# Two graph-convolution and two graph-attention layers with residual additions

A Trainium2 kernel in raw Bass, and a series of changes to it. Each change is traced through the code, then its result is given.

The kernel sorts edge columns into work items of `G` = 4 columns, each item tied to one 128-node tile, and stores them packed in `work`. For each layer a `linear` phase multiplies node tiles by weights, and an `agg` phase, before `linear` in layers 0 and 1 and after it in layers 2 and 3, gathers source rows of `table` into ring slots, builds selection or softmax weights, multiplies them on the tensor engine and adds the PSUM result into `acc`. Each engine runs its own stream in raw blocks, so semaphores, many counted per item or per tile (`steps`, `evac`, `chain`, `v_ready`, `z_ready` and others), are the only order between engines. Layers 2 and 3 keep a running softmax maximum in `top` and `mT` and rescale `acc` for each item.

## The inputs

The reference program's inputs, by name, type and shape:

~~~text
x: float32 [3125, 768]
src: int32 [50000]
dst: int32 [50000]
L0_gnn_W1: float32 [768, 768]
L0_gnn_b1: float32 [768]
L0_gnn_W2: float32 [768, 768]
L0_gnn_b2: float32 [768]
L1_gnn_W1: float32 [768, 768]
L1_gnn_att_src1: float32 [768]
L1_gnn_att_dst1: float32 [768]
L1_gnn_b1: float32 [768]
L1_gnn_W2: float32 [768, 768]
L1_gnn_att_src2: float32 [768]
L1_gnn_att_dst2: float32 [768]
L1_gnn_b2: float32 [768]
~~~

## The kernel

This version passes the check below. Parts that the changes do not touch are left out, as marked.

~~~python
from contextlib import ExitStack
import concourse.bass as bass
from concourse import mybir
P = 128
ALU = mybir.AluOpType
ACT = mybir.ActivationFunctionType
AX = mybir.AxisListType
F32 = mybir.dt.float32
I32 = mybir.dt.int32
BF16 = mybir.dt.bfloat16
ds = bass.ds
SLOPE = 0.2
EPS = 1e-5
FAR = -1.0e30
G = 4
RING = (3, 3, 4, 4)
OPEN = 1
CH = 9
TBITS = 5
def build(nc, x, src, dst, W1, b1, W2, b2, Wg1, as1, ad1, bg1, Wg2, as2, ad2, bg2, out):
    N, D = x.shape
    E = src.shape[0]
    NT = -(-N // P)
    LAST = N - (NT - 1) * P
    HALF = NT // 2
    KC = D // P
    ROW = D + 4
    ONE, ASRC, EXT = D, D + 1, D + 2
    FULL, REST = E // P, E % P
    COLS = FULL + 1
    EB = -(-(COLS + 2 * G) // P)
    PAD = NT * P - 1
    NOWHERE = COLS + 1
    BIG = EB * P
    WORK = -(-(NT * -(-COLS // G) + 2 * max(RING) + 1) // 512) * 512
    DB = 14
    BATCHES = (COLS + 1) // DB
    XC = 5
    assert 0 < REST and N % P and NT == 2 * HALF + 1 and BATCHES * DB == COLS + 1 and NT < 1 << TBITS
    assert NT % XC == 0 and BATCHES % 2 == 0
    with ExitStack() as ctx:
        def sb(name, shape, dt=F32):
            return ctx.enter_context(nc.sbuf_tensor(name, shape, dt))
        def sem(name):
            return ctx.enter_context(nc.semaphore(name))
        def sems(name, n):
            return [sem(f"{name}_{k}") for k in range(n)]
        table = nc.dram_tensor("table", [NT * P, ROW], F32)
        x1_dram = nc.dram_tensor("x1_dram", [NT * P, D], F32)
        acc = sb("acc", [P, NT, ROW])
        wbuf = sb("wbuf", [P, 2, KC, EXT])
        ring = sb("ring", [P, 3, G, ROW])
        adrow = sb("adrow", [P, NT * P])
        S = sb("S", [P, 3, G, P])
        V = sb("V", [P, G, P])
        T = sb("T", [P, G, P])
        diag = sb("diag", [P, 2, P])
        cand = sb("cand", [P, 4, 4])
        colid_b = sb("colid_b", [P, P], BF16)
        zero_b = sb("zero_b", [P, P], BF16)
        bB = sb("bB", [P, D])
        attB = sb("attB", [P, 2, D])
        work = sb("work", [1, WORK], I32)
        total = sb("total", [1, 1], I32)
        srcI = sb("srcI", [P, EB * P], I32)
# ... lines 66 to 80 left out
        PS = ctx.enter_context(nc.psum_tensor("PS", [P, 8 * 512], F32))
        def banks(k, n=512):
            return PS[:, 512 * k:512 * k + n]
# ... lines 84 to 86 left out
        ybuf = [ring[:, 1, 2 + b, 0:D] for b in range(2)]
        wnat = [ring[:, c // G, c % G, 0:D] for c in range(KC)]
        eint = [ring[:, 2, k, 0:EB * P].bitcast(I32) for k in range(2)]
        eflt = [ring[:, 2, 2 + k, 0:EB * P] for k in range(2)]
# ... lines 91 to 103 left out
        flat = "p a b -> p (a b)"
        Vf, Tf = V[:].rearrange(flat), T[:].rearrange(flat)
        spare = wbuf[:, 0, :, :].rearrange(flat)
        def carve(o, n):
            return spare[:, o:o + n * G].rearrange("p (a b) -> p a b", a=G)
# ... lines 109 to 112 left out
        apart = spare[:, o:o + G * P // 2].bitcast(BF16).rearrange("p (a b) -> p a b", a=G)
        assert o + G * P // 2 <= KC * EXT
        Sf = S[:].rearrange("p r a b -> p (r a b)")
        padded = sem("padded")
# ... lines 117 to 177 left out
        def tile(a, t, n=None):
            v = a[:, ds(t, 1), :] if n is None else a[:, ds(t, 1), 0:n]
            return v.rearrange("p a c -> p (a c)")
        def wide(v):
            return v.rearrange("(o d) -> o d", o=1).broadcast_to([P, D])
        STEPS0 = [G * r for r in RING]
        BANKS = (3, 3, 2, 2)
# ... lines 185 to 190 left out
        def open_up(eng, group):
            for s, n in opened_by[group]:
                eng.sem_inc(s, n)
        def at(l, b, u):
            return l * (HALF + 1 - b) + u
        def at_act(l, b, u):
            return at(max(l - 1, 0), b, u)
        def at_step(l, b, u):
            return at(l - 1, b, u)
        def at_ad(l, b, u):
            return at(l - 2, b, u)
        def rounds(eng, l):
            v = eng.value_load(total[0:1, 0:1], min_val=1, max_val=NT * -(-COLS // G))
            most = -(-NT * -(-COLS // G) // RING[l])
            if RING[l] == 4:
                return eng.snap((v + 3) >> 2).with_bounds(min_val=1, max_val=most)
            return eng.snap(((v + 2) * 21846) >> 16).with_bounds(min_val=1, max_val=most)
        def item(eng, q):
            v = eng.value_load(work[0:1, ds(q, 1)], min_val=0, max_val=((NOWHERE + 1) << TBITS) - 1)
            j = eng.snap(v >> TBITS).with_bounds(min_val=0, max_val=NOWHERE)
            t = eng.snap(v & ((1 << TBITS) - 1)).with_bounds(min_val=0, max_val=NT - 1)
            return j, t
        def pairs(eng, step):
            with eng.Fori(0, HALF) as i:
                for b in range(2):
                    step(b, i, 2 * i + b)
            step(0, HALF, NT - 1)
        block = ctx.enter_context(nc.Block())
        @block.sync
        def _(sp):
# ... lines 221 to 235 left out
            sp.dma_start(acc[0:LAST, NT - 1, 0:D], x[(NT - 1) * P:N, :]).then_inc(x_in[NT // XC - 1], 16)
            sp.wait_ge(wnat_turned, KC)
            for c in range(KC):
                sp.dma_start(wnat[c], W2[c * P:(c + 1) * P, :]).then_inc(wnat_in, 16)
            def store0(b, u, t):
                sp.wait_ge(scaled, t + 1)
                sp.dma_start(tile(tab, t), tile(acc, t)).then_inc(stored[b], 16)
# ... lines 243 to 245 left out
            def store_rows(l):
                def store(b, u, t):
                    sp.wait_ge(post_act[b], OPEN + at_act(l, b, u) + 1)
                    sp.dma_start(tile(tab, t), tile(acc, t)).then_inc(stored[b], 16)
                return store
# ... lines 251 to 257 left out
            def load_x(b, u, t):
                sp.wait_ge(post_dve[b], OPEN + at(1, b, u))
                sp.dma_start(xin[b], tile(x_t, t)).then_inc(xr_in[b], 16)
            def store_x1(b, u, t):
                sp.wait_ge(post_dve[b], OPEN + at(1, b, u) + 1)
                sp.dma_start(tile(x1t, t), tile(acc, t, D)).then_inc(stored[b], 16)
            load_x(0, 0, 0)
            load_x(1, 0, 1)
            with sp.Fori(0, HALF - 1) as i:
                for b in range(2):
                    store_x1(b, i, 2 * i + b)
# ... lines 269 to 285 left out
            def load_x1(b, u, t):
                sp.wait_ge(fin[b], OPEN + u)
                sp.dma_start(xin[b], tile(x1t, t)).then_inc(x1r_in[b], 16)
            def store_out(b, u, t):
                sp.wait_ge(fin[b], OPEN + u + 1)
                sp.dma_start(tile(out_t, t), ybuf[b]).then_inc(out_stored[b], 16)
            load_x1(0, 0, 0)
            load_x1(1, 0, 1)
            with sp.Fori(0, HALF - 1) as i:
                for b in range(2):
                    store_out(b, i, 2 * i + b)
# ... lines 297 to 303 left out
            sp.wait_ge(out_stored[1], OPEN + 16 * HALF)
        @block.gpsimd
        def _(pool):
            nc.gpsimd.memset(eint[0], PAD).then_inc(padded, 1)
            nc.gpsimd.memset(eint[1], 0).then_inc(padded, 1)
            nc.gpsimd.memset(acc[:, NT - 1, :], 0.0).then_inc(padded, 1)
            for a, pattern, m in ((colid[:], [[1, P]], 0), (rowid[:], [[0, 1]], 1), (tbase[:], [[P, NT]], 0),
                                  (colid_b[:], [[1, P]], 0), (iota512, [[1, 512]], 0)):
                nc.gpsimd.iota(a, pattern=pattern, base=0, channel_multiplier=m,
                               allow_small_or_imprecise_dtypes=True).then_inc(consts, 1)
            nc.gpsimd.memset(acc[:, 0:NT - 1, D:ROW], 0.0).then_inc(consts, 1)
            pool.wait_ge(work_ready, 2)
            def gather(l, r, q, j):
                pool.wait_ge(steps[l], G * q + (G if l < 2 else 1))
                nc.gpsimd.tensor_copy(idx[:, r, :], srcI[:, ds(j, G)]).then_inc(staged[l], 1)
                pool.wait_ge(staged[l], q + 1)
                for s in range(G):
                    if l >= 2 and s:
                        pool.wait_ge(steps[l], G * q + s + 1)
                    if l >= 2 or s == 0:
                        nc.gpsimd.sem_inc(idx_seen, 1)
                    nc.gpsimd.indirect_dma_start(
                        out=rows[r][:, s, :], out_offset=None, in_=table[:, :],
                        in_offset=bass.IndirectOffsetOnAxis(ap=idx[:, r, s:s + 1], axis=0),
                    ).then_inc(gathered[l][r], 16)
            for l in range(4):
                k = (0, 1, 3, 4)[l]
                n = rounds(pool, l)
                pool.wait_ge(stored[0], 16 * at(k, 0, HALF) + 16)
                pool.wait_ge(stored[1], 16 * at(k, 1, HALF))
                if l == 0:
                    pool.wait_ge(wnat_turned, 2 * KC)
                for r in range(RING[l]):
                    gather(l, r, r, item(pool, r)[0])
                with pool.Fori(0, n) as i:
                    for r in range(RING[l]):
                        q = RING[l] * (i + 1) + r
                        gather(l, r, q, item(pool, q)[0])
                for r in range(RING[l]):
                    pool.wait_ge(gathered[l][r], 16 * G * n + 16 * G)
                nc.gpsimd.sem_inc(pool_done[l], 1)
        @block.scalar
        def _(act):
            open_up(act, "act")
            def keep_wt(k):
                act.wait_ge(wnat_turned, k + 1)
                l, c = divmod(k, KC)
                nc.scalar.copy(wbuf[:, l, :, P * c:P * c + P],
                               banks(2 * (k % 2), D).rearrange("p (c f) -> p c f", f=P)).then_inc(wt_kept, 1)
            for k in range(KC):
                keep_wt(k)
            act.wait_ge(to_root, 1)
            nc.scalar.activation(dinv[:], lnbias[:], ACT.Sqrt).then_inc(rooted, 1)
            act.wait_ge(to_root, 2)
            nc.scalar.activation(rstd[:], lnscale[:], ACT.Sqrt).then_inc(rooted, 1)
            for k in range(KC, 2 * KC):
                keep_wt(k)
            act.wait_ge(ln_ready, 1)
            def scale0(b, u, t):
                nc.scalar.activation(tile(acc, t, D), tile(acc, t, D), ACT.Relu, bias=lnbias[:, ds(t, 1)],
                                     scale=lnscale[:, ds(t, 1)]).then_inc(scaled, 1)
            pairs(act, scale0)
            def far(l, r, u, q, first=False):
                act.wait_ge(local[l], q + 1)
                if not first:
                    act.wait_ge(v_ready[l], q)
                for s in range(G):
                    last = nc.scalar.activation(apart[:, s, :], colid[:], ACT.Square, scale=-1.0,
                                                bias=dloc[:, r, s:s + 1])
                last.then_inc(squared[l], 1)
                act.wait_ge(squared[l], q + 1)
                act.wait_ge(gathered[l][r], 16 * G * u + 16 * G)
                if not first:
                    act.wait_ge(chain[l], CH * q - CH + 1)
                    act.wait_ge(u_ready[l], q)
                for s in range(G):
                    last = nc.scalar.activation(V[:, s, :], apart[:, s, :], ACT.Identity, scale=FAR,
                                                bias=rows[r][:, s, ASRC:ASRC + 1])
                last.then_inc(v_ready[l], 1)
            def weigh(l, r, q):
                act.wait_ge(chain[l], CH * q + CH)
                act.wait_ge(steps[l], G * q + G)
                nc.scalar.activation(sel[r].rearrange(flat), logits[r % 2].rearrange(flat), ACT.Exp).then_inc(p_ready[l], 1)
                nc.scalar.activation(cand[:, r, 3:4], cand[:, r, 2:3], ACT.Exp).then_inc(alpha_ready[l], 1)
            def agg(l):
                if l < 2:
                    return
                def keep_ad(b, u, t):
                    act.wait_ge(ad_wide[b], OPEN + at_ad(l, b, u) + 1)
                    nc.scalar.copy(adrow[:, ds(t * P, P)], banks(6 + b, P)).then_inc(ad_kept[b], 1)
                pairs(act, keep_ad)
                n = rounds(act, l)
                far(l, 0, 0, 0, first=True)
                far(l, 1, 0, 1)
                weigh(l, 0, 0)
                far(l, 2, 0, 2)
                weigh(l, 1, 1)
                with act.Fori(0, n) as i:
                    for r in range(4):
                        far(l, (r + 3) % 4, i + (r + 3) // 4, 4 * i + r + 3)
                        weigh(l, (r + 2) % 4, 4 * i + r + 2)
            def linear(l):
                def z_stage(b, u, t):
                    if l == 3:
                        act.wait_ge(z_pre[b], u + 1)
                    act.wait_ge(turned[b], OPEN + at(l, b, u))
                    if l < 2:
                        ins = nc.scalar.copy(zst[b], tile(acc, t, D))
                    elif l == 2:
                        ins = nc.scalar.activation(zst[b], tile(acc, t, D), ACT.Relu, bias=lnbias[:, ds(t, 1)],
                                                   scale=lnscale[:, ds(t, 1)])
                    else:
                        ins = nc.scalar.activation(zst[b], ybuf[b], ACT.Relu)
                    ins.then_inc(z_ready[b], 1)
                def keep_zT(b, u, t):
                    act.wait_ge(turned[b], OPEN + at(l, b, u) + 1)
                    act.wait_ge(multiplied[b], OPEN + at(l, b, u))
                    nc.scalar.copy(zT[b], banks(4 + 2 * b, D)).then_inc(zT_ready[b], 1)
                def post(b, u, t):
                    if l == 0:
                        act.wait_ge(post_dve[b], OPEN + at(0, b, u) + 1)
                        nc.scalar.activation(tile(acc, t, D), ybuf[b], ACT.Relu,
                                             scale=dinv[:, ds(t, 1)]).then_inc(post_act[b], 1)
                    elif l >= 2:
                        act.wait_ge(post_dve[b], OPEN + at(l, b, u) + 1)
                        nc.scalar.copy(tile(acc, t, D), banks(2 * b, D)).then_inc(post_act[b], 1)
# ... lines 430 to 440 left out
                keep_zT(0, 0, 0)
                with act.Fori(0, HALF - 1) as i:
                    for b in range(2):
                        keep_zT(1 - b, i + b, 2 * i + b + 1)
                        z_stage(b, i + 1, 2 * i + b + 2)
                        post(b, i, 2 * i + b)
                keep_zT(1, HALF - 1, NT - 2)
                z_stage(0, HALF, NT - 1)
# ... lines 449 to 464 left out
        def _(dve):
            count = [0]
            def done(ins):
                count[0] += 1
                ins.then_inc(prep, 1)
                dve.wait_ge(prep, count[0])
# ... lines 471 to 495 left out
            done(vec.tensor_copy(dhi, eint[0]))
            done(vec.tensor_scalar(wl[:, 8:9], rowid[:], float(P), None, ALU.mult))
            done(vec.tensor_scalar(wl[:, 9:10], rowid[:], float(P), float(P - 1), ALU.mult, ALU.add))
            dve.wait_ge(spans_wide, 2)
            cov, tmp = Vf[:, 0:COLS], Tf[:, 0:COLS]
            done(vec.tensor_scalar(tmp, banks(3, COLS), wl[:, 8:9], None, ALU.is_ge))
            done(vec.scalar_tensor_tensor(out=cov, in0=banks(2, COLS), scalar=wl[:, 9:10], in1=tmp,
                                          op0=ALU.is_le, op1=ALU.mult))
            done(vec.scalar_tensor_tensor(out=tmp, in0=iota512[:, 0:COLS], scalar=1.0, in1=cov, op0=ALU.add, op1=ALU.mult))
            done(vec.tensor_reduce(wl[:, 10:11], tmp, AX.X, ALU.max))
            done(vec.scalar_tensor_tensor(out=tmp, in0=iota512[:, 0:COLS], scalar=-float(BIG), in1=cov, op0=ALU.add, op1=ALU.mult))
            done(vec.tensor_reduce(wl[:, 11:12], tmp, AX.X, ALU.min))
            done(vec.tensor_scalar(wl[:, 11:12], wl[:, 11:12], float(BIG), None, ALU.add))
            done(vec.tensor_tensor(wl[:, 12:13], wl[:, 10:11], wl[:, 11:12], ALU.subtract))
            done(vec.tensor_scalar(wl[:, 12:13], wl[:, 12:13], float(G - 1), 0.0, ALU.add, ALU.max))
            done(vec.tensor_copy(wli[:, 0:1], wl[:, 12:13]))
            done(vec.tensor_scalar(wli[:, 1:2], wli[:, 0:1], G.bit_length() - 1, None, ALU.logical_shift_right))
# ... lines 513 to 517 left out
            shift = float(1 << TBITS)
            done(vec.scalar_tensor_tensor(out=wl[:, 17:18], in0=wl[:, 14:15], scalar=-float(G), in1=wl[:, 11:12], op0=ALU.mult, op1=ALU.add))
            done(vec.tensor_scalar(wl[:, 17:18], wl[:, 17:18], -float(NOWHERE), shift, ALU.add, ALU.mult))
            done(vec.tensor_tensor(wl[:, 17:18], wl[:, 17:18], rowid[:], ALU.add))
            done(vec.memset(wl[:, 18:19], G * shift))
            for c in range(WORK // 512):
                if c:
                    dve.wait_ge(items_kept, c)
                q = Sf[:, 0:512]
                done(vec.tensor_scalar(q, iota512, 512.0 * c, None, ALU.add))
                done(vec.tensor_scalar(Tf, q, wl[:, 14:15], None, ALU.is_ge))
                done(vec.scalar_tensor_tensor(out=Vf, in0=q, scalar=wl[:, 16:17], in1=Tf, op0=ALU.is_lt, op1=ALU.mult))
                vec.tensor_tensor(Sf[:, 512:1024], Vf, q, ALU.mult).then_inc(cover_ready, 1)
                dve.wait_ge(items_ready, c + 1)
                vec.tensor_scalar(work[:, 512 * c:512 * c + 512], PS[0:1, 5 * 512:6 * 512], NOWHERE * shift, None,
                                  ALU.add).then_inc(items_kept, 1)
            def hot(b, u, j):
                dve.wait_ge(hots_used[b], OPEN + u)
                vec.tensor_tensor(hot_lo[b], dlo[:, ds(j, DB)].unsqueeze(2).broadcast_to([P, DB, P]),
                                  colid_b[:].unsqueeze(1).broadcast_to([P, DB, P]), ALU.is_equal)
                vec.tensor_tensor(hot_hi[b][:, :, 0:NT], dhi[:, ds(j, DB)].unsqueeze(2).broadcast_to([P, DB, NT]),
                                  colid_b[:, 0:NT].unsqueeze(1).broadcast_to([P, DB, NT]), ALU.is_equal).then_inc(hots[b], 1)
            with dve.Fori(0, BATCHES // 2) as i:
                for b in range(2):
                    hot(b, i, (2 * i + b) * DB)
            dve.wait_ge(degrees, 1)
            vec.tensor_scalar(lnbias[:], banks(6, NT), 1.0, None, ALU.add).then_inc(to_root, 1)
            def stats(t):
                for h in range(2):
                    ins = vec.bn_stats(bn[:, ds(t, 1), h, :].rearrange("p a c -> p (a c)"),
                                       acc[:, ds(t, 1), h * (D // 2):(h + 1) * (D // 2)].rearrange("p a c -> p (a c)"))
                return ins
            def aggregate():
                for t in range(NT):
                    ins = vec.bn_aggr(mv[:, t, :], bn[:, t, :, :].rearrange("p a c -> p (a c)"))
                done(ins)
                vec.tensor_scalar(lnscale[:], mv[:, :, 1], EPS, None, ALU.add).then_inc(to_root, 1)
            for k in range(NT // XC):
                dve.wait_ge(x_in[k], 16 if k < NT // XC - 1 else 32)
                for t in range(XC * k, XC * k + XC):
                    ins = stats(t)
            done(ins)
            aggregate()
            dve.wait_ge(rooted, 1)
            done(vec.reciprocal(dinv[:], dinv[:]))
            dve.wait_ge(rooted, 2)
            done(vec.reciprocal(rstd[:], rstd[:]))
            done(vec.tensor_tensor(lnscale[:], rstd[:], dinv[:], ALU.mult))
            vec.scalar_tensor_tensor(out=lnbias[:], in0=mv[:, :, 0], scalar=-1.0, in1=lnscale[:],
                                     op0=ALU.mult, op1=ALU.mult).then_inc(ln_ready, 1)
            def place(l, r, j, t):
                vec.tensor_scalar(dloc[:, r, :], dstF[:, ds(j, G)], tbase[:, ds(t, 1)], None,
                                  ALU.subtract).then_inc(local[l], 1)
            def select(l, r, q):
                place(l, r, *item(dve, q))
                dve.wait_ge(steps[l], G * q + G)
                dve.wait_ge(local[l], q + 1)
                for s in range(G):
                    ins = vec.tensor_scalar(S[:, r, s, :], colid[:], dloc[:, r, s:s + 1], None, ALU.is_equal)
                ins.then_inc(masked[l], 1)
            def raise_max(l, r, q, t):
                k = CH * q
                a = cand[:, r, :]
                T = logits[r % 2]
                Tf = T.rearrange(flat)
                dve.wait_ge(v_ready[l], q + 1)
                dve.wait_ge(p_ready[l], q + 1)
                vec.tensor_tensor(T, V[:], adrow[:, ds(t * P, P)].unsqueeze(1).broadcast_to([P, G, P]),
                                  ALU.add).then_inc(chain[l], 1)
                dve.wait_ge(u_ready[l], q + 1)
                vec.tensor_reduce(a[:, 0:1], banks(4 + r % 2), AX.X, ALU.max).then_inc(chain[l], 1)
                dve.wait_ge(chain[l], k + 2)
                vec.scalar_tensor_tensor(out=top[:, ds(t, 1)], in0=a[:, 0:1], scalar=adT[:, ds(t, 1)], in1=top[:, ds(t, 1)],
                                         op0=ALU.add, op1=ALU.max).then_inc(chain[l], 1)
                dve.wait_ge(chain[l], k + 3)
                vec.scalar_tensor_tensor(out=a[:, 1:2], in0=top[:, ds(t, 1)], scalar=SLOPE, in1=top[:, ds(t, 1)],
                                         op0=ALU.mult, op1=ALU.max).then_inc(chain[l], 1)
                dve.wait_ge(chain[l], k + 4)
                vec.tensor_scalar(diag[:, r % 2, :], ident[:], a[:, 1:2], None, ALU.mult).then_inc(chain[l], 1)
                vec.tensor_tensor(a[:, 2:3], mT[:, ds(t, 1)], a[:, 1:2], ALU.subtract).then_inc(chain[l], 1)
                vec.scalar_tensor_tensor(out=Tf, in0=Tf, scalar=SLOPE, in1=Tf, op0=ALU.mult, op1=ALU.max).then_inc(chain[l], 1)
                dve.wait_ge(chain[l], k + 6)
                vec.tensor_scalar(mT[:, ds(t, 1)], a[:, 1:2], 1.0, None, ALU.mult).then_inc(chain[l], 1)
            def less_max(l, r, q):
                dve.wait_ge(chain[l], CH * q + 8)
                dve.wait_ge(m_wide[l], q + 1)
                vec.tensor_tensor(logits[r % 2], logits[r % 2], banks(6 + r % 2, P).unsqueeze(1).broadcast_to([P, G, P]),
                                  ALU.subtract).then_inc(chain[l], 1)
            def evacuate(l, r, q, t):
                b = BANKS[l]
                dve.wait_ge(steps[l], STEPS0[l] + G * q + G)
                dve.wait_ge(evac[l], q + b)
                if l < 2:
                    ins = vec.tensor_tensor(tile(acc, t, D), tile(acc, t, D), banks(2 * (r % b), D), ALU.add)
                else:
                    dve.wait_ge(alpha_ready[l], q + 1)
                    ins = vec.scalar_tensor_tensor(out=tile(acc, t, EXT), in0=tile(acc, t, EXT), scalar=cand[:, r, 3:4],
                                                   in1=banks(2 * (r % b), EXT), op0=ALU.mult, op1=ALU.add)
                ins.then_inc(evac[l], 1)
            def agg(l):
                k = (0, 1, 3, 4)[l]
                if l >= 2:
                    def ad_to_diag(b, u, t):
                        dve.wait_ge(ad_wide[b], OPEN + at_ad(l, b, u))
                        vec.tensor_scalar(diag[:, b, :], ident[:], adT[:, ds(t, 1)], None, ALU.mult).then_inc(ad_diag[b], 1)
                    pairs(dve, ad_to_diag)
                    dve.wait_ge(ad_kept[0], OPEN + at_ad(l, 0, HALF) + 1)
                    dve.wait_ge(ad_kept[1], OPEN + at_ad(l, 1, HALF))
                dve.wait_ge(stored[0], 16 * at(k, 0, HALF) + 16)
                dve.wait_ge(stored[1], 16 * at(k, 1, HALF))
                n = rounds(dve, l)
                if l < 2:
                    select(l, 0, 0)
                    select(l, 1, 1)
                    with dve.Fori(0, n) as i:
                        for r in range(3):
                            select(l, (r + 2) % 3, 3 * i + r + 2)
                            evacuate(l, r, 3 * i + r, item(dve, 3 * i + r)[1])
                else:
                    for r in range(4):
                        place(l, r, *item(dve, r))
                    for r in range(3):
                        raise_max(l, r, r, item(dve, r)[1])
                        less_max(l, r, r)
                    place(l, 0, *item(dve, 4))
                    with dve.Fori(0, n) as i:
                        tiles = {0: item(dve, 4 * i)[1]}
                        for r in range(4):
                            q = 4 * i + r
                            evacuate(l, r, q, tiles[r])
                            if r < 2:
                                tiles[r + 3] = item(dve, q + 3)[1]
                            raise_max(l, (r + 3) % 4, q + 3, tiles[r + 3])
                            j, tiles[r + 5] = item(dve, q + 5)
                            place(l, (r + 1) % 4, j, tiles[r + 5])
                            if r < 2:
                                tiles[r + 1] = item(dve, q + 1)[1]
                            less_max(l, (r + 3) % 4, q + 3)
                dve.wait_ge(evac[l], BANKS[l] + RING[l] * n)
                dve.sem_inc(agg_done[l], 1)
            def extend(k, l):
                dve.wait_ge(w_in[k], 16)
                dve.wait_ge(att_in[k], 32)
                for c in range(KC):
                    for m in range(2):
                        done(vec.tensor_tensor_reduce(out=adrow[:, 0:D], in0=wbuf[:, k, c, 0:D], in1=attB[:, m, :],
                                                      scale=1.0, scalar=0.0, op0=ALU.mult, op1=ALU.add,
                                                      accum_out=wbuf[:, k, c, D + m:D + m + 1]))
                dve.sem_inc(ext_ready[k], 1)
            def linear(l):
# ... lines 668 to 671 left out
                bias = {0: 0, 1: 1, 3: 2}.get(l)
                if bias is not None:
                    dve.wait_ge(bias_in[bias], 16)
                if l == 3:
                    done(vec.reciprocal(rden[:], acc[:, :, ONE]))
                def pre(b, u, t):
                    if l == 3:
                        dve.wait_ge(z_ready[b], OPEN + at(3, b, u))
                        vec.scalar_tensor_tensor(out=ybuf[b], in0=tile(acc, t, D), scalar=rden[:, ds(t, 1)], in1=bB[:],
                                                 op0=ALU.mult, op1=ALU.add).then_inc(z_pre[b], 1)
                def post(b, u, t):
                    dve.wait_ge(multiplied[b], OPEN + at(l, b, u) + 1)
                    psum = banks(2 * b, EXT)
                    if l < 2:
                        if l == 0:
                            dve.wait_ge(post_act[b], OPEN + at_act(0, b, u))
                        ins = vec.scalar_tensor_tensor(out=ybuf[b], in0=psum[:, 0:D], scalar=dinv[:, ds(t, 1)], in1=bB[:],
                                                       op0=ALU.mult, op1=ALU.add)
                        if l == 0:
                            ins.then_inc(post_dve[b], 1)
                            return
                        ins.then_inc(post_step[b], 1)
                        dve.wait_ge(post_step[b], 2 * at_step(1, b, u) + 1)
                        dve.wait_ge(xr_in[b], 16 * u + 16)
                        vec.tensor_tensor(tile(acc, t, D), ybuf[b], xin[b], ALU.add).then_inc(post_step[b], 1)
                        dve.wait_ge(post_step[b], 2 * at_step(1, b, u) + 2)
                        stats(t).then_inc(post_dve[b], 1)
                        return
                    a = c2[:, b, :]
                    vec.tensor_copy(a, psum[:, D:D + 2]).then_inc(post_step[b], 1)
                    dve.wait_ge(post_step[b], 2 * at_step(l, b, u) + 1)
                    vec.tensor_scalar(acc[:, ds(t, 1), ASRC], a[:, 0:1], 1.0, None, ALU.mult)
                    vec.tensor_scalar(adT[:, ds(t, 1)], a[:, 1:2], 1.0, None, ALU.mult)
                    vec.tensor_tensor(top[:, ds(t, 1)], a[:, 0:1], a[:, 1:2], ALU.add).then_inc(post_step[b], 1)
                    dve.wait_ge(post_step[b], 2 * at_step(l, b, u) + 2)
                    vec.scalar_tensor_tensor(out=mT[:, ds(t, 1)], in0=top[:, ds(t, 1)], scalar=SLOPE, in1=top[:, ds(t, 1)],
                                             op0=ALU.mult, op1=ALU.max).then_inc(post_dve[b], 1)
                if l >= 2:
                    done(vec.memset(acc[:, :, ONE], 1.0))
                pre(0, 0, 0)
                pre(1, 0, 1)
                with dve.Fori(0, HALF - 1) as i:
                    for b in range(2):
                        pre(b, i + 1, 2 * i + b + 2)
                        post(b, i, 2 * i + b)
                pre(0, HALF, NT - 1)
                post(0, HALF - 1, NT - 3)
                post(1, HALF - 1, NT - 2)
                post(0, HALF, NT - 1)
                if l == 1:
                    dve.wait_ge(post_dve[0], OPEN + at(1, 0, HALF) + 1)
                    aggregate()
                    dve.wait_ge(rooted, 3)
                    done(vec.reciprocal(rstd[:], rstd[:]))
                    done(vec.tensor_copy(lnscale[:], rstd[:]))
                    vec.scalar_tensor_tensor(out=lnbias[:], in0=mv[:, :, 0], scalar=-1.0, in1=rstd[:],
                                             op0=ALU.mult, op1=ALU.mult).then_inc(ln_ready, 1)
                if l == 2:
                    dve.wait_ge(post_dve[0], OPEN + at(2, 0, HALF) + 1)
                    extend(1, 3)
# ... lines 732 to 744 left out
            def final(b, u, t):
                dve.wait_ge(out_stored[b], OPEN + 16 * u)
                vec.scalar_tensor_tensor(out=ybuf[b], in0=tile(acc, t, D), scalar=rden[:, ds(t, 1)], in1=bB[:],
                                         op0=ALU.mult, op1=ALU.add).then_inc(fin_step[b], 1)
                dve.wait_ge(fin_step[b], u + 1)
                dve.wait_ge(x1r_in[b], 16 * u + 16)
                vec.tensor_tensor(ybuf[b], ybuf[b], xin[b], ALU.add).then_inc(fin[b], 1)
            pairs(dve, final)
        @block.tensor
        def _(pe):
# ... lines 755 to 770 left out
            mm(banks(4)[:, 1:2], ones[:], wl[:, 13:14], start=True, stop=True).then_inc(offsets_ready, 1)
            for c in range(WORK // 512):
                pe.wait_ge(cover_ready, c + 1)
                o = PS[0:1, 5 * 512:6 * 512]
                mm(o, wl[:, 17:18], Vf, start=True, stop=False)
                mm(o, wl[:, 18:19], Sf[:, 512:1024], start=False, stop=True).then_inc(items_ready, 1)
            def turn_w(k):
                pe.wait_ge(wnat_in, 16 * KC * (1 + k // KC))
                if k >= 2:
                    pe.wait_ge(wt_kept, k - 1)
                for c in range(KC):
                    ins = nc.tensor.transpose(banks(2 * (k % 2), D)[:, P * c:P * c + P], wnat[k % KC][:, P * c:P * c + P], ident[:])
                ins.then_inc(wnat_turned, 1)
            pe.wait_ge(items_kept, WORK // 512)
            for k in range(KC):
                turn_w(k)
            mm(banks(6, NT), zero_b[:], colid_b[:, 0:NT], start=True, stop=False)
            with pe.Fori(0, BATCHES // 2) as i:
                for b in range(2):
                    pe.wait_ge(hots[b], i + 1)
# ... lines 791 to 793 left out
            mm(banks(6, NT), zero_b[:], colid_b[:, 0:NT], start=False, stop=True).then_inc(degrees, 1)
            for k in range(KC, 2 * KC):
                turn_w(k)
            pe.wait_ge(wt_kept, 2 * KC)
            def product(l, r, s):
                width = D if l < 2 else EXT
                b = 2 * (r % BANKS[l])
                mm(banks(b), sel[r][:, s, :], rows[r][:, s, 0:512], start=(s == 0), stop=(s == G - 1))
                mm(banks(b + 1, width - 512), sel[r][:, s, :], rows[r][:, s, 512:width],
                   start=(s == 0), stop=(s == G - 1)).then_inc(steps[l], 1)
            def turn_v(l, r, q):
                pe.wait_ge(v_ready[l], q + 1)
                for s in range(G):
                    ins = nc.tensor.transpose(banks(4 + r % 2)[:, P * s:P * s + P], V[:, s, :], ident[:])
                ins.then_inc(u_ready[l], 1)
            def widen_m(l, r, q):
                pe.wait_ge(chain[l], CH * q + 5)
                mm(banks(6 + r % 2, P), ones[:], diag[:, r % 2, :], start=True, stop=True).then_inc(m_wide[l], 1)
            def agg(l):
                if l >= 2:
                    def widen_ad(b, u, t):
                        pe.wait_ge(ad_diag[b], at_ad(l, b, u) + 1)
                        pe.wait_ge(ad_kept[b], OPEN + at_ad(l, b, u))
                        mm(banks(6 + b, P), ones[:], diag[:, b, :], start=True, stop=True).then_inc(ad_wide[b], 1)
                    pairs(pe, widen_ad)
                    for q in range(2):
                        turn_v(l, q, q)
                        widen_m(l, q, q)
                n = rounds(pe, l)
                with pe.Fori(0, n) as i:
                    for r in range(RING[l]):
                        q = RING[l] * i + r
                        if l < 2:
                            pe.wait_ge(masked[l], q + 1)
                        else:
                            pe.wait_ge(p_ready[l], 2 + q + 1)
                        pe.wait_ge(evac[l], q + 1)
                        pe.wait_ge(gathered[l][r], 16 * G * i + 16 * G)
                        product(l, r, 0)
                        if l >= 2:
                            turn_v(l, r, q + 2)
                        product(l, r, 1)
                        product(l, r, 2)
                        product(l, r, 3)
                        if l >= 2:
                            widen_m(l, r, q + 2)
                if l >= 2:
                    turn_v(l, 0, 4 * n + 2)
                    widen_m(l, 0, 4 * n + 2)
            def linear(l):
                width = D if l < 2 else EXT
                def turn_z(b, u):
                    pe.wait_ge(z_ready[b], OPEN + at(l, b, u) + 1)
                    pe.wait_ge(zT_ready[b], OPEN + at(l, b, u))
                    for c in range(KC):
                        ins = nc.tensor.transpose(banks(4 + 2 * b, D)[:, P * c:P * c + P], zst[b][:, P * c:P * c + P], ident[:])
                    ins.then_inc(turned[b], 1)
                def multiply(b, u):
                    pe.wait_ge(zT_ready[b], OPEN + at(l, b, u) + 1)
                    pe.wait_ge(post_dve[b], OPEN + at(l, b, u))
                    if l >= 2:
                        pe.wait_ge(post_act[b], OPEN + at_act(l, b, u))
                    for c in range(KC):
                        z = zT[b][:, P * c:P * c + P]
                        mm(banks(2 * b), z, wbuf[:, l % 2, c, 0:512], start=(c == 0), stop=(c == KC - 1))
                        ins = mm(banks(2 * b + 1, width - 512), z, wbuf[:, l % 2, c, 512:width],
                                 start=(c == 0), stop=(c == KC - 1))
                    ins.then_inc(multiplied[b], 1)
                if l >= 2:
                    pe.wait_ge(ext_ready[l - 2], 1)
                turn_z(0, 0)
                with pe.Fori(0, HALF) as i:
                    for b in range(2):
                        turn_z(1 - b, i + b)
# ... lines 868 to 877 left out
def kernel(x, src, dst, L0_gnn_W1, L0_gnn_b1, L0_gnn_W2, L0_gnn_b2, L1_gnn_W1, L1_gnn_att_src1, L1_gnn_att_dst1,
           L1_gnn_b1, L1_gnn_W2, L1_gnn_att_src2, L1_gnn_att_dst2, L1_gnn_b2):
    import numpy as np
    import concourse.bacc as bacc
    from concourse.bass_utils import run_bass_kernel_spmd
    given = {
# ... lines 884 to 890 left out
    args = [nc.dram_tensor(k, a.shape, mybir.dt.from_np(a.dtype), kind="ExternalInput").ap() for k, a in arrays.items()]
    out = nc.dram_tensor("out", arrays["in_x"].shape, F32, kind="ExternalOutput").ap()
# ... lines 893 to 896 left out
~~~

## The check

Each version is built for the chip and then run in the instruction-level simulator with its race detector on. The run must end, and the outputs must be finite and agree with the reference within bounds. A version can fail by a data race (a PSUM bank conflict among them), a semaphore race, a deadlock, NaN or inf, wrong values, a read of memory that it has not written, or a refusal by the build. The simulator fills memory that was never written with NaN and refuses most reads of bytes that still belong to an earlier tile.

## Change 1, to the kernel above

~~~diff
--- before.py
+++ after.py
@@ -709,14 +709,10 @@
                 if l >= 2:
                     done(vec.memset(acc[:, :, ONE], 1.0))
                 pre(0, 0, 0)
-                pre(1, 0, 1)
-                with dve.Fori(0, HALF - 1) as i:
+                with dve.Fori(0, HALF) as i:
                     for b in range(2):
-                        pre(b, i + 1, 2 * i + b + 2)
+                        pre(1 - b, i + b, 2 * i + b + 1)
                         post(b, i, 2 * i + b)
-                pre(0, HALF, NT - 1)
-                post(0, HALF - 1, NT - 3)
-                post(1, HALF - 1, NT - 2)
                 post(0, HALF, NT - 1)
                 if l == 1:
                     dve.wait_ge(post_dve[0], OPEN + at(1, 0, HALF) + 1)
@@ -807,7 +803,7 @@
                     ins = nc.tensor.transpose(banks(4 + r % 2)[:, P * s:P * s + P], V[:, s, :], ident[:])
                 ins.then_inc(u_ready[l], 1)
             def widen_m(l, r, q):
-                pe.wait_ge(chain[l], CH * q + 5)
+                pe.wait_ge(chain[l], CH * q + 6)
                 mm(banks(6 + r % 2, P), ones[:], diag[:, r % 2, :], start=True, stop=True).then_inc(m_wide[l], 1)
             def agg(l):
                 if l >= 2:
~~~

The change makes `pre` in the vector engine's `linear` run one tile ahead of `post` instead of two, and raises the count on `chain[l]` that `widen_m` waits for by one. Two things are to be checked: whether every `z_pre[b]` and `post_dve[b]` count another engine waits for stays reachable in the new order, and whether `chain[l]` at `CH * q + 6` implies `diag` is written and precedes `less_max`.

`pre` acts only at `l == 3`. The new order is `pre` of tile 0, then `pre` of tile t+1 before `post` of tile t. `HALF` trips plus `post(0, HALF, NT - 1)` give NT calls of each, so the totals of `z_pre[b]` and `post_dve[b]` are unchanged. The scalar engine's `z_stage` of tile t+2 now waits for a `pre` that stands behind `post` of t. That `post` waits for `multiplied[b]` of t, and the product needs `keep_zT` of t, which the scalar loop issues before `z_stage` of t+2. The tensor engine's loop calls `turn_z(1 - b, i + b)`, tile t+1, for each tile t, and the `z_stage` behind it needs `pre` of t+1, which still precedes `post` of t. `pre` itself waits for the `z_stage` two tiles back. No circle arises.

In `raise_max` the increments of `chain[l]` are add, reduce, `top`, `a[:, 1:2]`, `diag` as the fifth, subtract as the sixth, slope, `mT`; `less_max` gives the ninth. Counts only rise, so `CH * q + 6` implies the `CH * q + 5` that the passing kernel waits for; the Trainium skill's page "PSUM — Partial Sum Buffer" calls VectorE's queue strict FIFO, so it lies one op past `diag`. The first six ops of item q never wait for `m_wide[l]` of q; only `less_max` does, so the count is reached before it.

Verdict: it passes the check.

Result: the version passed the check.

## Change 2, on top of change 1

~~~diff
--- before.py
+++ after.py
@@ -313,7 +313,8 @@
                                allow_small_or_imprecise_dtypes=True).then_inc(consts, 1)
             nc.gpsimd.memset(acc[:, 0:NT - 1, D:ROW], 0.0).then_inc(consts, 1)
             pool.wait_ge(work_ready, 2)
-            def gather(l, r, q, j):
+            def gather(l, r, u, q):
+                j, _ = item(pool, q)
                 pool.wait_ge(steps[l], G * q + (G if l < 2 else 1))
                 nc.gpsimd.tensor_copy(idx[:, r, :], srcI[:, ds(j, G)]).then_inc(staged[l], 1)
                 pool.wait_ge(staged[l], q + 1)
@@ -334,11 +335,10 @@
                 if l == 0:
                     pool.wait_ge(wnat_turned, 2 * KC)
                 for r in range(RING[l]):
-                    gather(l, r, r, item(pool, r)[0])
+                    gather(l, r, 0, r)
                 with pool.Fori(0, n) as i:
                     for r in range(RING[l]):
-                        q = RING[l] * (i + 1) + r
-                        gather(l, r, q, item(pool, q)[0])
+                        gather(l, r, i + 1, RING[l] * (i + 1) + r)
                 for r in range(RING[l]):
                     pool.wait_ge(gathered[l][r], 16 * G * n + 16 * G)
                 nc.gpsimd.sem_inc(pool_done[l], 1)
@@ -565,17 +565,19 @@
             done(vec.tensor_tensor(lnscale[:], rstd[:], dinv[:], ALU.mult))
             vec.scalar_tensor_tensor(out=lnbias[:], in0=mv[:, :, 0], scalar=-1.0, in1=lnscale[:],
                                      op0=ALU.mult, op1=ALU.mult).then_inc(ln_ready, 1)
-            def place(l, r, j, t):
+            def place(l, r, q):
+                j, t = item(dve, q)
                 vec.tensor_scalar(dloc[:, r, :], dstF[:, ds(j, G)], tbase[:, ds(t, 1)], None,
                                   ALU.subtract).then_inc(local[l], 1)
             def select(l, r, q):
-                place(l, r, *item(dve, q))
+                place(l, r, q)
                 dve.wait_ge(steps[l], G * q + G)
                 dve.wait_ge(local[l], q + 1)
                 for s in range(G):
                     ins = vec.tensor_scalar(S[:, r, s, :], colid[:], dloc[:, r, s:s + 1], None, ALU.is_equal)
                 ins.then_inc(masked[l], 1)
-            def raise_max(l, r, q, t):
+            def raise_max(l, r, q):
+                _, t = item(dve, q)
                 k = CH * q
                 a = cand[:, r, :]
                 T = logits[r % 2]
@@ -586,24 +588,26 @@
                                   ALU.add).then_inc(chain[l], 1)
                 dve.wait_ge(u_ready[l], q + 1)
                 vec.tensor_reduce(a[:, 0:1], banks(4 + r % 2), AX.X, ALU.max).then_inc(chain[l], 1)
+                dve.wait_ge(chain[l], k + 1)
+                vec.scalar_tensor_tensor(out=Tf, in0=Tf, scalar=SLOPE, in1=Tf, op0=ALU.mult, op1=ALU.max).then_inc(chain[l], 1)
                 dve.wait_ge(chain[l], k + 2)
                 vec.scalar_tensor_tensor(out=top[:, ds(t, 1)], in0=a[:, 0:1], scalar=adT[:, ds(t, 1)], in1=top[:, ds(t, 1)],
                                          op0=ALU.add, op1=ALU.max).then_inc(chain[l], 1)
-                dve.wait_ge(chain[l], k + 3)
+                dve.wait_ge(chain[l], k + 4)
                 vec.scalar_tensor_tensor(out=a[:, 1:2], in0=top[:, ds(t, 1)], scalar=SLOPE, in1=top[:, ds(t, 1)],
                                          op0=ALU.mult, op1=ALU.max).then_inc(chain[l], 1)
-                dve.wait_ge(chain[l], k + 4)
+                dve.wait_ge(chain[l], k + 5)
                 vec.tensor_scalar(diag[:, r % 2, :], ident[:], a[:, 1:2], None, ALU.mult).then_inc(chain[l], 1)
                 vec.tensor_tensor(a[:, 2:3], mT[:, ds(t, 1)], a[:, 1:2], ALU.subtract).then_inc(chain[l], 1)
-                vec.scalar_tensor_tensor(out=Tf, in0=Tf, scalar=SLOPE, in1=Tf, op0=ALU.mult, op1=ALU.max).then_inc(chain[l], 1)
-                dve.wait_ge(chain[l], k + 6)
+                dve.wait_ge(chain[l], k + 7)
                 vec.tensor_scalar(mT[:, ds(t, 1)], a[:, 1:2], 1.0, None, ALU.mult).then_inc(chain[l], 1)
             def less_max(l, r, q):
                 dve.wait_ge(chain[l], CH * q + 8)
                 dve.wait_ge(m_wide[l], q + 1)
                 vec.tensor_tensor(logits[r % 2], logits[r % 2], banks(6 + r % 2, P).unsqueeze(1).broadcast_to([P, G, P]),
                                   ALU.subtract).then_inc(chain[l], 1)
-            def evacuate(l, r, q, t):
+            def evacuate(l, r, q):
+                _, t = item(dve, q)
                 b = BANKS[l]
                 dve.wait_ge(steps[l], STEPS0[l] + G * q + G)
                 dve.wait_ge(evac[l], q + b)
@@ -632,26 +636,19 @@
                     with dve.Fori(0, n) as i:
                         for r in range(3):
                             select(l, (r + 2) % 3, 3 * i + r + 2)
-                            evacuate(l, r, 3 * i + r, item(dve, 3 * i + r)[1])
+                            evacuate(l, r, 3 * i + r)
                 else:
                     for r in range(4):
-                        place(l, r, *item(dve, r))
+                        place(l, r, r)
                     for r in range(3):
-                        raise_max(l, r, r, item(dve, r)[1])
+                        raise_max(l, r, r)
                         less_max(l, r, r)
-                    place(l, 0, *item(dve, 4))
                     with dve.Fori(0, n) as i:
-                        tiles = {0: item(dve, 4 * i)[1]}
                         for r in range(4):
                             q = 4 * i + r
-                            evacuate(l, r, q, tiles[r])
-                            if r < 2:
-                                tiles[r + 3] = item(dve, q + 3)[1]
-                            raise_max(l, (r + 3) % 4, q + 3, tiles[r + 3])
-                            j, tiles[r + 5] = item(dve, q + 5)
-                            place(l, (r + 1) % 4, j, tiles[r + 5])
-                            if r < 2:
-                                tiles[r + 1] = item(dve, q + 1)[1]
+                            place(l, r, q + 4)
+                            raise_max(l, (r + 3) % 4, q + 3)
+                            evacuate(l, r, q)
                             less_max(l, (r + 3) % 4, q + 3)
                 dve.wait_ge(evac[l], BANKS[l] + RING[l] * n)
                 dve.sem_inc(agg_done[l], 1)
~~~

The change moves the `item` loads into the helpers, runs `place` and `raise_max` before `evacuate`, and applies the slope to `Tf` earlier in `raise_max`. Two things are to be checked: whether `raise_max` for `q + 3` can finish with `evac[l]` counting only items before `q`, and whether each `chain[l]` count, `widen_m`'s `CH * q + 6` included, covers the write its waiter needs.

In iteration q, `raise_max` of q + 3 waits for `v_ready`, `p_ready` and `u_ready` at q + 4. `p_ready[l]`, opened at 2, needs only `weigh` of q + 1, whose `chain` and `steps` counts are older. The last comes from `turn_v` in the tensor engine's step q + 1 (after its loop for the last q), which starts at `evac[l]` = q + 2. `evac[l]` opens at `BANKS[l]` = 2, so that count means items 0 to q - 1, and `evacuate` of q may follow. `far` of q + 3 needs `local[l]` = q + 4, given by the preceding iteration's `place`, and gathers needing `steps[l]` up to 4q + 16, which is 16 opened plus q items. `place` of q + 4 overwrites slot r of `dloc`, already read, since the preceding `raise_max` awaited `v_ready` q + 3.

The increments now run add, reduce, slope, `top`, `a[:, 1:2]`, `diag`, subtract, `mT`, `less_max`. The waits k + 1, k + 2, k + 4, k + 5 and k + 7 end on the add, reduce, `top`, `a[:, 1:2]` and the subtract. Since VectorE's queue is strict FIFO, `widen_m` at 6 ends on `diag` itself, as 5 did in the first kernel, and `less_max` at 8 covers the slope.

Verdict: it passes the check.

Result: the version passed the check.

## Change 3, on top of change 2

~~~diff
--- before.py
+++ after.py
@@ -32,7 +32,7 @@
     PAD = NT * P - 1
     NOWHERE = COLS + 1
     BIG = EB * P
-    WORK = -(-(NT * -(-COLS // G) + 2 * max(RING) + 1) // 512) * 512
+    WORK = -(-(NT * -(-COLS // G) + 2 * max(RING)) // 512) * 512
     DB = 14
     BATCHES = (COLS + 1) // DB
     XC = 5
@@ -365,8 +365,6 @@
             pairs(act, scale0)
             def far(l, r, u, q, first=False):
                 act.wait_ge(local[l], q + 1)
-                if not first:
-                    act.wait_ge(v_ready[l], q)
                 for s in range(G):
                     last = nc.scalar.activation(apart[:, s, :], colid[:], ACT.Square, scale=-1.0,
                                                 bias=dloc[:, r, s:s + 1])
~~~

The change removes the `v_ready[l]` wait ahead of the `Square` activations in `far` and drops one entry from `WORK` before rounding. Two things are to be checked: whether the previous item's `Identity` activations are ordered to finish reading `apart` before `Square` overwrites it, and whether `work` holds every index that `gather` and the vector engine's helpers pass to `item`.

`apart` is a slice of `spare`, which is `wbuf[:, 0, :, :]`. `far` of item 0 writes it with four `Square` activations, waits for `squared[l]`, then reads it with four `Identity` activations whose only increment is on `v_ready[l]`. `far(l, 1, 0, 1)` comes next, and its first `Square` now waits only for `local[l]` at 2. The prologue's `place` calls raise that before any `raise_max`, so it carries nothing about item 0's `Identity`. The last wait seen covers item 0's `Square` writes. The write of slice 0 of `apart` is thus unordered with the `Identity` read of slice 0 in `wbuf`: a data race.

The waits on `chain[l]` and `u_ready[l]` stand after the `Square` and protect only `V`. By the Trainium skill's page "ScalarE: Activation LUTs" such activations take about 387 ns and overlap by 93 ns, and the read lies four activations back, so these timings suggest that the read would end first on a chip; the detector still asks for a wait that covers it.

`work` keeps at least M + 8 entries, with M = `NT * -(-COLS // G)`, against a largest index of M + 6.

Verdict: it fails with a data race.

Result: the version failed with a data race.

~~~text
RaceCondition: Single-core race (core 0)
WRITE(wbuf) without proper synchronization with prior op READ(wbuf) which is Activation instruction #270, but this WRITE is only synchronized with Activation instructions through #269.
Prior Instruction I-2055 : ACT Activation wait:S[gathered2_0]>=64 out=[dt.float32@V_set:[[512, 128], [1, 128]]] in=[dt.bfloat16@wbuf_set+8224:[[18480, 128], [1, 128]], dt.float32@ring_set+769:[[9264, 128], [1, 1]], -1000000000000000000000000000000, 0] func=ActivationFunctionType.Identity 
Current Instruction I-2060 : ACT Activation wait:S[local2]>=2 out=[dt.bfloat16@wbuf_set+8224:[[18480, 128], [1, 128]]] in=[dt.float32@colid_set:[[128, 128], [1, 128]], dt.float32@dloc_set+4:[[16, 128], [1, 1]], -1, 0] func=ActivationFunctionType.Square 
~~~
